# Spreading the layer norm and the first-layer product of the vertex features over the four steps of each edge trip

A Trainium2 kernel in raw Bass, reviewed for correctness before it was run.

## The reference

~~~python
import numpy as np
import jax
import jax.numpy as jnp
def _softmax(x, axis=-1):
    return jax.nn.softmax(x, axis=axis)
def _gelu(x):
    return jax.nn.gelu(x, approximate=True)
def _silu(x):
    return jax.nn.silu(x)
def _sigmoid(x):
    return jax.nn.sigmoid(x)
def _layernorm(x, axis=-1, eps=1e-05):
    m = jnp.mean(x, axis=axis, keepdims=True)
    v = jnp.var(x, axis=axis, keepdims=True)
    return (x - m) / jnp.sqrt(v + eps)
def _scatter_add(tgt, idx, src, axis=0):
    return tgt.at[idx].add(src)
def _segment_sum(src, seg, n):
    return jax.ops.segment_sum(src, seg, n)
kernel_name = 'mk_gnn_ffn_d1_gnn_r8_6e23d5'
def setup_inputs(seed: int=0):
    np.random.seed(seed)
    _w = jnp.asarray
    def _rec_inputs():
        import jax
        import jax.numpy as jnp
        _gk = jax.random.key(seed)
        x = -0.0002117 + 1 * jax.random.normal(jax.random.fold_in(_gk, 1), (6250, 256), jnp.float32)
        src = jax.random.randint(jax.random.fold_in(_gk, 2), (100000,), 0, 6250, jnp.int32)
        dst = jnp.minimum((6250 * jax.random.uniform(jax.random.fold_in(_gk, 3), (100000,)) ** 2.0).astype(jnp.int32), 49999)
        _o = jnp.argsort(dst, stable=True)
        src = src[_o]
        dst = dst[_o]
        edge_attr_256 = -6.47781e-05 + 0.999943 * jax.random.normal(jax.random.fold_in(_gk, 11), (100000, 256), jnp.float32)
        return (x, src, dst, edge_attr_256)
    x, src, dst, edge_attr_256 = _rec_inputs()
    def _L0_gnn_setup():
        import jax, jax.numpy as jnp
        import numpy as np
        N_VERTEX = 12500
        N_EDGE = 100000
        HIDDEN = 256
        key = jax.random.key(seed)
        ks = jax.random.split(key, 10)
        d = HIDDEN
        vertex_features = jax.random.normal(ks[0], (N_VERTEX, d), dtype=jnp.float32)
        edge_features = jax.random.normal(ks[1], (N_EDGE, d), dtype=jnp.float32)
        edge_index = jax.random.randint(ks[2], (2, N_EDGE), 0, N_VERTEX, dtype=jnp.int64)
        def lin(k, fan_in, fan_out):
            lim = 1.0 / np.sqrt(fan_in)
            kw, kb = jax.random.split(k)
            W = jax.random.uniform(kw, (fan_in, fan_out), minval=-lim, maxval=lim, dtype=jnp.float32)
            b = jax.random.uniform(kb, (fan_out,), minval=-lim, maxval=lim, dtype=jnp.float32)
            return (W, b)
        W1, b1 = lin(ks[3], 2 * d, d)
        W2, b2 = lin(ks[4], d, d)
        W3, b3 = lin(ks[5], d, d)
        return {'vertex_features': vertex_features, 'edge_features': edge_features, 'edge_index': edge_index, 'W1': W1, 'b1': b1, 'W2': W2, 'b2': b2, 'W3': W3, 'b3': b3}
    _L0_gnn_all = _L0_gnn_setup()
    _L0_gnn_in = {k: v for k, v in _L0_gnn_all.items() if k in ('W1', 'b1', 'W2', 'b2', 'W3', 'b3')}
    del _L0_gnn_all
    def _L0_ffn_setup():
        import jax, jax.numpy as jnp
        import numpy as np
        DIM = 256
        H = 8
        D = 64
        G = 64
        INNER = H * D
        SCALE = D ** (-0.5)
        key = jax.random.key(seed)
        ks = jax.random.split(key, 12)
        B, N = (4, 2048)
        x = jax.random.normal(ks[0], (B, N, DIM), dtype=jnp.float32)
        s = lambda fan_in: 1.0 / np.sqrt(fan_in)
        W_fx = jax.random.normal(ks[1], (DIM, INNER), dtype=jnp.float32) * s(DIM)
        b_fx = jnp.zeros((INNER,), dtype=jnp.float32)
        W_x = jax.random.normal(ks[2], (DIM, INNER), dtype=jnp.float32) * s(DIM)
        b_x = jnp.zeros((INNER,), dtype=jnp.float32)
        A = jax.random.normal(ks[3], (G, D), dtype=jnp.float32)
        Q, _ = jnp.linalg.qr(A.T)
        W_slice = Q[:, :G].astype(jnp.float32)
        b_slice = jnp.zeros((G,), dtype=jnp.float32)
        W_q = jax.random.normal(ks[4], (D, D), dtype=jnp.float32) * s(D)
        W_k = jax.random.normal(ks[5], (D, D), dtype=jnp.float32) * s(D)
        W_v = jax.random.normal(ks[6], (D, D), dtype=jnp.float32) * s(D)
        W_out = jax.random.normal(ks[7], (INNER, DIM), dtype=jnp.float32) * s(INNER)
        b_out = jnp.zeros((DIM,), dtype=jnp.float32)
        temperature = jnp.ones((1, H, 1, 1), dtype=jnp.float32) * 0.5
        return {'x': x, 'W_fx': W_fx, 'b_fx': b_fx, 'W_x': W_x, 'b_x': b_x, 'W_slice': W_slice, 'b_slice': b_slice, 'W_q': W_q, 'W_k': W_k, 'W_v': W_v, 'W_out': W_out, 'b_out': b_out, 'temperature': temperature}
    _L0_ffn_all = _L0_ffn_setup()
    _L0_ffn_in = {k: v for k, v in _L0_ffn_all.items() if k in ('W_fx', 'b_fx', 'W_x', 'b_x', 'W_slice', 'b_slice', 'W_q', 'W_k', 'W_v', 'W_out', 'b_out', 'temperature')}
    del _L0_ffn_all
    return {'x': x, 'src': src, 'dst': dst, 'edge_attr_256': edge_attr_256, 'L0_gnn_W1': _L0_gnn_in['W1'], 'L0_gnn_b1': _L0_gnn_in['b1'], 'L0_gnn_W2': _L0_gnn_in['W2'], 'L0_gnn_b2': _L0_gnn_in['b2'], 'L0_gnn_W3': _L0_gnn_in['W3'], 'L0_gnn_b3': _L0_gnn_in['b3'], 'L0_ffn_W_fx': _L0_ffn_in['W_fx'], 'L0_ffn_b_fx': _L0_ffn_in['b_fx'], 'L0_ffn_W_x': _L0_ffn_in['W_x'], 'L0_ffn_b_x': _L0_ffn_in['b_x'], 'L0_ffn_W_slice': _L0_ffn_in['W_slice'], 'L0_ffn_b_slice': _L0_ffn_in['b_slice'], 'L0_ffn_W_q': _L0_ffn_in['W_q'], 'L0_ffn_W_k': _L0_ffn_in['W_k'], 'L0_ffn_W_v': _L0_ffn_in['W_v'], 'L0_ffn_W_out': _L0_ffn_in['W_out'], 'L0_ffn_b_out': _L0_ffn_in['b_out'], 'L0_ffn_temperature': _L0_ffn_in['temperature']}
def reference(x, src, dst, edge_attr_256, L0_gnn_W1, L0_gnn_b1, L0_gnn_W2, L0_gnn_b2, L0_gnn_W3, L0_gnn_b3, L0_ffn_W_fx, L0_ffn_b_fx, L0_ffn_W_x, L0_ffn_b_x, L0_ffn_W_slice, L0_ffn_b_slice, L0_ffn_W_q, L0_ffn_W_k, L0_ffn_W_v, L0_ffn_W_out, L0_ffn_b_out, L0_ffn_temperature):
    import jax
    import jax.numpy as jnp
    def _L0_gnn_ref(vertex_features, edge_features, edge_index, W1, b1, W2, b2, W3, b3):
        import jax, jax.numpy as jnp
        import numpy as np
        N_VERTEX = 12500
        N_EDGE = 100000
        HIDDEN = 256
        num_vertex = vertex_features.shape[0]
        receivers_idx = edge_index[1]
        aggr = jax.ops.segment_sum(edge_features, receivers_idx, num_segments=num_vertex)
        collected = jnp.concatenate([vertex_features, aggr], axis=-1)
        h = jax.nn.relu(collected @ W1 + b1)
        h = jax.nn.relu(h @ W2 + b2)
        return h @ W3 + b3
    def _L0_ffn_ref(x, W_fx, b_fx, W_x, b_x, W_slice, b_slice, W_q, W_k, W_v, W_out, b_out, temperature):
        import jax, jax.numpy as jnp
        import numpy as np
        DIM = 256
        H = 8
        D = 64
        G = 64
        INNER = H * D
        SCALE = D ** (-0.5)
        B, N, _ = x.shape
        fx_mid = (x @ W_fx + b_fx).reshape(B, N, H, D).transpose(0, 2, 1, 3)
        x_mid = (x @ W_x + b_x).reshape(B, N, H, D).transpose(0, 2, 1, 3)
        temp = jnp.clip(temperature, 0.1, 5.0)
        slice_weights = jax.nn.softmax((x_mid @ W_slice + b_slice) / temp, axis=-1)
        slice_norm = slice_weights.sum(axis=2)
        slice_token = jnp.einsum('bhnc,bhng->bhgc', fx_mid, slice_weights)
        slice_token = slice_token / (slice_norm[..., None] + 1e-05)
        q = slice_token @ W_q
        k = slice_token @ W_k
        v = slice_token @ W_v
        attn = jax.nn.softmax(jnp.einsum('bhgc,bhkc->bhgk', q, k) * SCALE, axis=-1)
        out_slice = jnp.einsum('bhgk,bhkc->bhgc', attn, v)
        out_x = jnp.einsum('bhgc,bhng->bhnc', out_slice, slice_weights)
        out_x = out_x.transpose(0, 2, 1, 3).reshape(B, N, INNER)
        return out_x @ W_out + b_out
    edge_index = jnp.stack([src, dst])
    x = x + _L0_gnn_ref(_layernorm(x, axis=-1), edge_attr_256, edge_index, L0_gnn_W1, L0_gnn_b1, L0_gnn_W2, L0_gnn_b2, L0_gnn_W3, L0_gnn_b3)
    x = x + _L0_ffn_ref(_layernorm(x, axis=-1)[None], L0_ffn_W_fx, L0_ffn_b_fx, L0_ffn_W_x, L0_ffn_b_x, L0_ffn_W_slice, L0_ffn_b_slice, L0_ffn_W_q, L0_ffn_W_k, L0_ffn_W_v, L0_ffn_W_out, L0_ffn_b_out, L0_ffn_temperature)[0]
    return x
_drawn_inputs = setup_inputs
def setup_inputs(seed=0):
    import zlib
    import numpy as np
    out = dict(_drawn_inputs(seed))
    spreads = {'L0_ffn_b_fx': (0.0, 0.1),
     'L0_ffn_b_x': (0.0, 0.8),
     'L0_ffn_b_slice': (0.0, 2.0),
     'L0_ffn_b_out': (0.0, 0.1),
     'L0_ffn_temperature': (0.5, 0.6)}
    factors = {'L0_gnn_b1': 8.0,
     'L0_gnn_b2': 3.196,
     'L0_ffn_W_x': 8.0,
     'L0_ffn_W_slice': 8.0,
     'L0_ffn_W_q': 8.0,
     'L0_ffn_W_k': 8.0}
    for name, (base, spread) in spreads.items():
        noise = np.random.default_rng([zlib.crc32(name.encode()), seed]).standard_normal(out[name].shape)
        drawn = base * np.exp(spread * noise) if base else spread * noise
        out[name] = jnp.asarray(drawn.astype(out[name].dtype))
    for name, factor in factors.items():
        out[name] = (out[name] * factor).astype(out[name].dtype)
    return out
~~~

## The kernel before

This version passed the check below.

Parts that the change does not touch are left out, as marked.

~~~python
from contextlib import ExitStack
import concourse.bass as bass
from concourse import mybir
F32 = mybir.dt.float32
BF16 = mybir.dt.bfloat16
I32 = mybir.dt.int32
ALU = mybir.AluOpType
ACT = mybir.ActivationFunctionType
AX = mybir.AxisListType
P = 128
UNROLL = 4
WINDOW = 64
ROWS_PER_PART = 2
GROUP = P * ROWS_PER_PART
CHUNK_GROUPS = 4
SPLIT = 2
WHOLE = CHUNK_GROUPS - SPLIT
EPS_LN = 1e-5
EPS_NORM = 1e-5
CREDIT = 16
def past(t, n):
    return not isinstance(t, int) or t >= n
def before(t, n):
    return not isinstance(t, int) or t < n
def run_steps(eng, step, total, peel_front, loop_trips):
    first = peel_front * UNROLL
    for t in range(first):
# ... lines 28 to 33 left out
def build(nc, x, dst, edges, w1, b1, w2, b2, w3, b3, w_fx, b_fx, w_x, b_x, w_slice, b_slice,
          w_q, w_k, w_v, w_out, b_out, temperature, out):
    N, F = x.shape
    E = edges.shape[0]
    KF = F // P
    H = temperature.shape[1]
    D, G = w_slice.shape
    S = H * G
    PAIRS = S // P
    TILES = -(-N // P)
    NPAD = TILES * P
    LAST_ROWS = N - (TILES - 1) * P
    GROUPS = -(-E // GROUP)
    LAST_EDGES = E - (GROUPS - 1) * GROUP
    LAST_PARTS = LAST_EDGES // ROWS_PER_PART
    CHUNKS = -(-GROUPS // CHUNK_GROUPS)
    CHUNK_EDGES = CHUNK_GROUPS * GROUP
    FULL_CHUNKS = E // CHUNK_EDGES
    TAIL_GROUPS = GROUPS - FULL_CHUNKS * CHUNK_GROUPS
    EDGE_TRIPS = FULL_CHUNKS // UNROLL
    GTILES = -(-GROUPS // P)
    FULL_GTILES = GROUPS // P
    WIDE = 488
    WIDES = -(-(N + WINDOW) // WIDE)
    AGG = WIDE * WIDES
    SCALE = float(D) ** -0.5
    assert F == KF * P and P == 2 * G and D == G and S == 512 and AGG >= N + WINDOW
    assert LAST_EDGES % ROWS_PER_PART == 0 and 2 * EDGE_TRIPS == TILES - 1
    MLP_CHUNKS = (TILES - 1) // 4
    with ExitStack() as ctx:
        def sb(name, shape, dt=F32):
            return ctx.enter_context(nc.sbuf_tensor(name, shape, dt))
        def sem(name):
            return ctx.enter_context(nc.semaphore(name))
# ... lines 68 to 109 left out
        SPL = SPLIT * ROWS_PER_PART
        HOT = WHOLE * ROWS_PER_PART
# ... lines 112 to 168 left out
        ps = ctx.enter_context(nc.psum_tensor("ps", [P, 8, 512], F32))
# ... lines 170 to 253 left out
        def _(sp):
# ... lines 255 to 264 left out
            sp.dma_start(dst_i[whole:whole + 1, FULL_GTILES, LAST_EDGES:GROUP],
                         row[:, E - (GROUP - LAST_EDGES):E]).then_inc(dst_in, 16)
            def chunk(c, s, i):
                if past(c, UNROLL):
                    sp.wait_ge(sums_ready, c - UNROLL + 1)
# ... lines 270 to 273 left out
                else:
# ... lines 275 to 279 left out
                    sp.dma_start(ring[0:LAST_PARTS, s, TAIL_GROUPS - 1].rearrange("p k f -> p (k f)"),
                                 edges[e1:E, :].rearrange("(p k) f -> p (k f)",
                                                          k=ROWS_PER_PART)).then_inc(edge_in[s], 16)
                if s == 0 and before(c, FULL_CHUNKS - 1):
                    if past(c, UNROLL):
                        sp.wait_ge(x_in, i * 16)
                    sp.dma_start(tiles_of(i * 2, 2),
                                 x[bass.ds(i * (2 * P), 2 * P), :].rearrange("(t p) f -> p t f", p=P)
                                 ).then_inc(x_in, 16)
            run_steps(sp, chunk, CHUNKS, 1, EDGE_TRIPS - 1)
            sp.wait_ge(x_clear, 1)
            sp.dma_start(x_sb[0:LAST_ROWS, TILES - 1, :], x[(TILES - 1) * P:N, :]).then_inc(x_tail_in, 16)
            sp.wait_ge(edges_done, 1)
            far = sp.value_load(far_i[0:1, 0:1], min_val=0, max_val=1)
            def reload(g, parts):
                sp.wait_ge(gen_group, g + 1)
                rows = bass.ds(g * GROUP, parts * ROWS_PER_PART)
                sp.dma_start(ring[0:parts, 0, 0].rearrange("p k f -> p (k f)"),
                             edges[rows, :].rearrange("(p k) f -> p (k f)", k=ROWS_PER_PART)).then_inc(gen_e_in, 16)
# ... lines 299 to 308 left out
            sp.dma_start(w3_sb, w3.rearrange("(k p) n -> p k n", p=P)).then_inc(w23_in, 16)
            sp.wait_ge(h1x_ready, 2 * (EDGE_TRIPS + 1))
            sp.dma_start(wx, w_x.rearrange("(k p) n -> p k n", p=P)).then_inc(fold_in, 16)
            sp.dma_start(bx_col, b_x.rearrange("(j p) -> p j", p=P), allow_slow_non_contiguous=True).then_inc(fold_in, 16)
# ... lines 313 to 328 left out
            def store(t, s, i):
                if s % 2 == 1:
                    sp.wait_ge(y_ready, t + 1)
                    sp.dma_start(out[bass.ds((t - 1) * P, 2 * P), :].rearrange("(t p) f -> p t f", p=P),
                                 o_sb[:, s - 1:s + 1, :]).then_inc(y_out[s // 2], 16)
                elif isinstance(t, int) and t == TILES - 1:
                    sp.wait_ge(y_ready, TILES)
                    sp.dma_start(out[t * P:N, :], o_sb[0:LAST_ROWS, s, :]).then_inc(y_out[0], 16)
            run_steps(sp, store, TILES, 0, MLP_CHUNKS)
            sp.wait_ge(y_out[0], 16 * (MLP_CHUNKS + 1))
            sp.wait_ge(y_out[1], 16 * MLP_CHUNKS)
        @block.gpsimd
        def _(pool):
# ... lines 342 to 353 left out
            pool.memset(agg[:, 1, :], 0.0).then_inc(agg_clear, 1)
            pool.memset(x_sb[:, TILES - 1, :], 0.0).then_inc(x_clear, 1)
            pool.wait_ge(consts, 7)
            def rstd(mv, dest, n, ready, tiles_ready, step_sem, done, count):
                pool.wait_ge(ready, tiles_ready)
                pool.tensor_tensor(var_e[:, 0:n], mv, eps[:, 0:n], ALU.add).then_inc(step_sem, 1)
                pool.wait_ge(step_sem, count)
                pool.tensor_tensor(dest, var_e[:, 0:n], half[:, 0:n], ALU.pow).then_inc(done, 1)
            def ln_pair(i, n):
                rstd(mv1[:, 0:n, 1], rstd1[:, 0:n], n, mv1_ready, i * 2 + n, var1_ready, rstd1_ready, i + 1)
            def low_part(c, b, parts, rows):
                pool.wait_ge(rest_ready, c + 1)
                if past(c, 2):
                    pool.wait_ge(sums_ready, c - 1)
                v = rest[0:parts, b, 0:rows, :].rearrange("p k f -> p (k f)")
                pool.tensor_tensor(low[0:parts, b, 0:rows, :].rearrange("p k f -> p (k f)"), v, upper(v),
                                   ALU.subtract).then_inc(low_ready, 1)
            def chunk(c, s, i):
                if before(c, FULL_CHUNKS - 2):
                    low_part(c + 2, s % 2, P, SPL)
                elif c == FULL_CHUNKS - 2:
                    low_part(c + 2, s % 2, LAST_PARTS, (TAIL_GROUPS - WHOLE) * ROWS_PER_PART)
                if s == 0 and before(c, FULL_CHUNKS - 1):
                    ln_pair(i, 2)
            low_part(0, 0, P, SPL)
            low_part(1, 1, P, SPL)
            run_steps(pool, chunk, CHUNKS, 0, EDGE_TRIPS - 1)
            ln_pair(EDGE_TRIPS, 1)
            pool.wait_ge(h1x_ready, 2 * (EDGE_TRIPS + 1))
            pool.memset(blk_s, 0.0).then_inc(blk_clear, 1)
            pool.wait_ge(edges_done, 2)
            pool.wait_ge(b3_in, 16)
            def add_b3(i, n):
                pool.tensor_tensor(tiles_of(i * 4, n), tiles_of(i * 4, n),
                                   b3_bc.unsqueeze(1).broadcast_to([P, n, F]), ALU.add).then_inc(xb3_ready, 1)
            def rstd_chunk(i, n):
                rstd(mv4[:, 0:n, 1], rstd2[:, bass.ds(i * 4, n)], n, mv2_ready, i * 4 + n, var2_ready,
                     rstd2_ready, i + 1)
            add_b3(0, 4)
            add_b3(1, 4)
            rstd_chunk(0, 4)
            with pool.Fori(1, MLP_CHUNKS - 1) as i:
                add_b3(i + 1, 4)
                pool.wait_ge(rstd2_ready, i)
# ... lines 398 to 405 left out
            def soft_step(t, s, i):
                if past(t, 1) and before(t, TILES + 1):
                    pool.wait_ge(sw_ready, t)
                    pool.wait_ge(sw_summed, t)
                    pool.tensor_tensor(sw_sum, sw_sum, soft[:, (s - 1) % UNROLL, :], ALU.add).then_inc(sw_summed, 1)
                if before(t, TILES):
                    pool.wait_ge(max_ready, t + 1)
                    v = soft[:, s, :].rearrange("p (h g) -> p h g", h=H)
                    pool.tensor_tensor(v, v, mx[:, s, :].unsqueeze(2).broadcast_to([P, H, G]),
                                       ALU.subtract).then_inc(shifted, 1)
            run_steps(pool, soft_step, TILES + 1, 1, (TILES - 1) // UNROLL - 1)
            pool.wait_ge(sw_tp, TILES)
            pool.wait_ge(sw_summed, TILES + 1)
            pool.memset(v_blk, 0.0).then_inc(att_clear, 1)
            pool.memset(a_blk, 0.0).then_inc(att_clear, 1)
            pool.wait_ge(late_in, 16 * 9)
            pool.wait_ge(att_t, 8)
            def residual(t, s, i):
                if past(t, UNROLL):
                    pool.wait_ge(y_ready, t - UNROLL + 1)
                pool.tensor_tensor(xo[:, s, :], x_sb[:, bass.ds(t, 1), :].rearrange("p a f -> p (a f)"),
                                   bout_bc, ALU.add).then_inc(xo_ready, 1)
            run_steps(pool, residual, TILES, 1, MLP_CHUNKS - 1)
        @block.scalar
        def _(act):
            act.dma_start(w1a_sb[:, :, :], w1[0:F, :].rearrange("(k p) n -> p k n", p=P)).then_inc(mlp_in, 16)
            act.dma_start(b1_sb[:, :], b1.rearrange("(m p) -> p m", p=P), allow_slow_non_contiguous=True).then_inc(mlp_in, 16)
            act.dma_start(b2_sb[:, :], b2.rearrange("(m p) -> p m", p=P), allow_slow_non_contiguous=True).then_inc(mlp_in, 16)
            act.wait_ge(mlp_in, 16 * 3)
            def ln_pair(i, n):
                act.wait_ge(ln_tp, i + 1)
                act.activation(ln_t[:, :, 0:n * P], ps[:, 4, :].rearrange("p (k c) -> p k c", k=KF)[:, :, 0:n * P],
                               ACT.Copy).then_inc(ln_t_ready, 1)
                act.wait_ge(h1x_psum, i + 1)
                for m in range(KF):
                    act.activation(h1x[:, m, bass.ds(i * 2 * P, n * P)], ps[:, 5, m * 256:m * 256 + n * P],
                                   ACT.Identity, bias=b1_sb[:, m:m + 1]).then_inc(h1x_ready, 1)
            with act.Fori(0, EDGE_TRIPS) as i:
                ln_pair(i, 2)
            ln_pair(EDGE_TRIPS, 1)
            def relus(i, cols):
                act.wait_ge(h1_sum, i + 1)
                act.activation(h1_t[:, :, 0:cols], h1_t[:, :, 0:cols], ACT.Relu).then_inc(h1_ready, 1)
                act.wait_ge(l2_psum, i + 1)
                for m in range(KF):
                    act.activation(h2_t[:, m, 0:cols], ps[:, 2 + m, 0:cols], ACT.Relu,
                                   bias=b2_sb[:, m:m + 1]).then_inc(h2_ready, 1)
            with act.Fori(0, MLP_CHUNKS) as i:
                relus(i, 4 * P)
            relus(MLP_CHUNKS, P)
            def copy_xn_t(t, b):
                act.wait_ge(tp_ready, t + 1)
                act.activation(xn_t[:, b], ps[:, 2 + b, 0:2 * P].rearrange("p (k n) -> p k n", k=KF),
                               ACT.Copy).then_inc(xn_t_ready, 1)
            def soft_step(t, s, i):
                if past(t, 3):
                    act.wait_ge(sw_tp, t - 2)
                    act.activation(sw_t[:, :, bass.ds((t - 3) * P, P)],
                                   ps[:, 6 + (s - 3) % 2, :].rearrange("p (j n) -> p j n", j=PAIRS),
                                   ACT.Copy).then_inc(sw_t_ready, 1)
                if before(t, TILES - 1):
                    if past(t, 1):
                        act.wait_ge(logits_ready, t)
                    copy_xn_t(t + 1, (s + 1) % 2)
                if before(t, TILES):
                    act.wait_ge(shifted, t + 1)
                    act.activation(soft[:, s, :], soft[:, s, :], ACT.Exp).then_inc(exp_ready, 1)
            copy_xn_t(0, 0)
            run_steps(act, soft_step, TILES + 3, 2, (TILES - 1) // UNROLL - 2)
            act.wait_ge(att_clear, 1)
            act.wait_ge(att_t, 4)
# ... lines 477 to 479 left out
            def stage_step(t, s, i):
                if past(t, UNROLL):
                    act.wait_ge(y_psum, t - UNROLL + 1)
                act.activation(stage[:, s, :].rearrange("p (j n) -> p j n", j=PAIRS),
                               sw_t[:, :, bass.ds(t * P, P)], ACT.Copy).then_inc(staged, 1)
            act.wait_ge(att_t, 8)
            run_steps(act, stage_step, TILES, 1, MLP_CHUNKS - 1)
        @block.vector
        def _(dve):
# ... lines 489 to 498 left out
            for t in range(GTILES):
                n = then(dve.tensor_scalar(rel_g[:, t, :], dst_f[:, t, :], base_col[:, t:t + 1], None, ALU.subtract))
            dve.wait_ge(prep_v, n)
            dve.wait_ge(prep_v, then(dve.tensor_reduce(far_col[:, :], rel_g, AX.X, ALU.max)))
            then(dve.tensor_reduce(far_one[:, :], far_col[:, :], AX.X, ALU.max))
            dve.wait_ge(prep_t, 1)
            for k in range(ROWS_PER_PART):
                for t in range(GTILES):
                    n = min(P, CHUNKS * CHUNK_GROUPS - t * P)
                    then(dve.tensor_copy(rel[:, t * P:t * P + n, k], ps[:, 6 + k, t * P:t * P + n]))
            dve.wait_ge(prep_t, 2)
# ... lines 510 to 513 left out
            dve.wait_ge(agg_clear, 2)
            dve.wait_ge(consts, 7)
            dve.tensor_scalar(row_ok[:, :], row_no[:, :], float(LAST_ROWS), None, ALU.is_lt).then_inc(groups_added, CREDIT)
            base_regs = [dve.alloc_register(f"base{n}") for n in range(UNROLL * CHUNK_GROUPS)]
            base_of = [None] * len(base_regs)
            def one_hot(dest, c, first, n, done):
                where = rel[:, bass.ds(c * CHUNK_GROUPS + first, n), :].rearrange("p g k -> p (g k)")
                shape = [P, n * ROWS_PER_PART, WINDOW]
                dve.tensor_tensor(dest, iota_w[:, :].unsqueeze(1).broadcast_to(shape),
                                  where.unsqueeze(2).broadcast_to(shape), ALU.is_equal).then_inc(done, 1)
            def hot_whole(c, b):
                one_hot(hot_f[:, b], c, 0, WHOLE, hot_ready)
            def hot_parts(c, b):
                one_hot(hot_b[:, b], c, WHOLE, SPLIT, hot_ready)
            def c_buf(s):
                return s % 2
            def split_rest(c, s, i, parts, rows, loads):
                dve.wait_ge(edge_in[s], i * 16 + loads * 16)
                v = ring[0:parts, s, WHOLE:, :, :].rearrange("p g k f -> p (g k f)")[:, 0:rows * F]
                dve.tensor_tensor(rest[0:parts, c_buf(s), 0:rows, :].rearrange("p k f -> p (k f)"), v, upper(v),
                                  ALU.subtract).then_inc(rest_ready, 1)
            def norm_stats(i, n):
                for a in range(n):
                    dve.bn_stats(bn6[:, a, :], x_sb[:, bass.ds(i * 2 + a, 1), :].rearrange("p a f -> p (a f)")
                                 ).then_inc(bn_done, 1)
                dve.wait_ge(bn_done, i * 2 + n)
                dve.tensor_copy(carrier[:, :], bn6[:, 0, 0:1])
                for a in range(n):
                    dve.bn_aggr(mv1[:, a, :], bn6[:, a, :]).then_inc(mv1_ready, 1)
            def norm_rows(i, n):
                dve.wait_ge(rstd1_ready, i + 1)
                for a in range(n):
                    dve.tensor_scalar(xn[:, a, :], x_sb[:, bass.ds(i * 2 + a, 1), :].rearrange("p a f -> p (a f)"),
                                      mv1[:, a, 0:1], rstd1[:, a:a + 1], ALU.subtract, ALU.mult).then_inc(xn1_ready, 1)
            def chunk(c, s, i):
                if s == 0:
                    dve.load(base_regs, base_i[0:1, bass.ds(i * (UNROLL * CHUNK_GROUPS), UNROLL * CHUNK_GROUPS)])
                    for n, r in enumerate(base_regs):
                        base_of[n] = dve.snap(r, min_val=0, max_val=N)
                dve.wait_ge(sums_ready, c + 1)
                ahead = []
                if before(c, FULL_CHUNKS - 2):
                    trip = i if s < 2 else i + 1
                    ahead.append(lambda: split_rest(c + 2, (s + 2) % UNROLL, trip, P, SPL, 1))
                elif c == FULL_CHUNKS - 2:
                    ahead.append(lambda: split_rest(c + 2, (s + 2) % UNROLL, (c + 2) // UNROLL, LAST_PARTS,
                                                    (TAIL_GROUPS - WHOLE) * ROWS_PER_PART, 2))
                if before(c, CHUNKS - 2):
                    ahead.append(lambda: hot_whole(c + 2, s % 2))
                    ahead.append(lambda: hot_parts(c + 2, s % 2))
                for g in range(CHUNK_GROUPS if before(c, FULL_CHUNKS) else TAIL_GROUPS):
                    dve.wait_ge(groups_added, c * CHUNK_GROUPS + (CREDIT + g))
                    win = agg[:, :, bass.ds(base_of[s * CHUNK_GROUPS + g], WINDOW)]
                    dve.tensor_tensor(win, win, ps[:, s, g * P:(g + 1) * P].rearrange("p (h n) -> p h n", h=KF),
                                      ALU.add).then_inc(groups_added, 1)
                    if ahead:
                        ahead.pop(0)()
                if before(c, FULL_CHUNKS - 1):
                    if s == 0:
                        dve.wait_ge(x_in, i * 16 + 16)
                        norm_stats(i, 2)
                    if s == 1:
                        norm_rows(i, 2)
            for c in range(2):
                hot_whole(c, c)
                split_rest(c, c, 0, P, SPL, 1)
                hot_parts(c, c)
            run_steps(dve, chunk, CHUNKS, 0, EDGE_TRIPS - 1)
            dve.wait_ge(x_tail_in, 16)
            norm_stats(EDGE_TRIPS, 1)
            norm_rows(EDGE_TRIPS, 1)
            dve.wait_ge(groups_added, CREDIT + GROUPS)
            dve.drain().then_inc(edges_done, 1)
            far = dve.value_load(far_i[0:1, 0:1], min_val=0, max_val=1)
            with dve.If(far > 0):
                for n in range(512 // WINDOW):
                    dve.tensor_scalar(g_iota[:, n * WINDOW:(n + 1) * WINDOW], iota_w[:, :], float(n * WINDOW), None,
                                      ALU.add).then_inc(gen_v, 1)
                dve.wait_ge(gen_v, 8)
                dve.drain().then_inc(gen_group, 1)
                PER_GROUP = 3 + WIDES
                def far_group(g, parts):
                    step = g * PER_GROUP + 8
                    dve.wait_ge(gen_d_in, g * 16 + 16)
                    dve.tensor_copy(g_abs[0:parts, :], g_dst[0:parts, :]).then_inc(gen_v, 1)
                    dve.tensor_scalar(g_cov[0:parts, :], rel[0:parts, bass.ds(g, 1), :].rearrange("p g k -> p (g k)"),
                                      float(WINDOW), float(4 * AGG), ALU.is_lt, ALU.mult).then_inc(gen_v, 1)
                    dve.wait_ge(gen_v, step + 2)
                    dve.tensor_tensor(g_abs[0:parts, :], g_abs[0:parts, :], g_cov[0:parts, :], ALU.add).then_inc(gen_v, 1)
                    for w in range(WIDES):
                        dve.wait_ge(gen_v, step + (3 + w))
                        dve.tensor_scalar(g_win[0:parts, :], g_abs[0:parts, :], float(w * WIDE), None,
                                          ALU.subtract).then_inc(gen_v, 1)
                        dve.wait_ge(gen_v, step + (4 + w))
                        for k in range(ROWS_PER_PART):
# ... lines 609 to 620 left out
            def add_h1(i, cols):
                dve.wait_ge(l1_psum, i + 1)
                dve.tensor_tensor(h1_t[:, :, 0:cols], ps[:, 0:2, 0:cols], h1x[:, :, bass.ds(i * 4 * P, cols)],
                                  ALU.add).then_inc(h1_sum, 1)
            def residual(i, n):
                if past(i, 1):
                    dve.wait_ge(var2_ready, i)
                dve.wait_ge(xb3_ready, i + 1)
# ... lines 629 to 634 left out
                for a in range(n):
                    dve.bn_stats(bn6[:, a, :], x_sb[:, bass.ds(i * 4 + a, 1), :].rearrange("p a f -> p (a f)")
                                 ).then_inc(bn2_done, 1)
                dve.wait_ge(bn2_done, i * 4 + n)
                dve.tensor_copy(carrier[:, :], bn6[:, 0, 0:1])
                for a in range(n):
                    dve.bn_aggr(mv4[:, a, :], bn6[:, a, :]).then_inc(mv2_ready, 1)
                dve.wait_ge(mv2_ready, i * 4 + n)
                dve.tensor_copy(mean2[:, bass.ds(i * 4, n)], mv4[:, 0:n, 0]).then_inc(mean2_ready, 1)
            def heads(v):
                return v.rearrange("p (h g) -> p h g", h=H)
            folded = [0]
            def fold_step(ins):
                ins.then_inc(fold_v, 1)
                folded[0] += 1
                return folded[0]
            dve.wait_ge(h1x_ready, 2 * (EDGE_TRIPS + 1))
            add_h1(0, 4 * P)
            dve.wait_ge(fold_in, 16 * 6)
# ... lines 654 to 666 left out
            for k in range(KF):
                fold_step(dve.tensor_tensor(heads(wc[:, k, :]), heads(ps[:, 6 + k, :]), inv_all, ALU.mult))
            add_h1(MLP_CHUNKS, P)
            residual(MLP_CHUNKS - 1, 4)
            dve.wait_ge(fold_t, 3)
            dve.wait_ge(fold_v, fold_step(dve.tensor_tensor(heads(c_bc), heads(ps[:, 6, :]),
                                                            bsl_bc.unsqueeze(1).broadcast_to([P, H, G]), ALU.add)))
            dve.wait_ge(fold_v, fold_step(dve.tensor_tensor(heads(c_bc), heads(c_bc), inv_all, ALU.mult)))
            residual(MLP_CHUNKS, 1)
            dve.wait_ge(rstd2_ready, MLP_CHUNKS + 1)
# ... lines 677 to 682 left out
            def soft_step(t, s, i):
                if before(t, TILES - 1):
                    normalise(t + 1, (s + 1) % UNROLL)
                if past(t, 1):
# ... lines 687 to 692 left out
                    if isinstance(t, int) and t == TILES:
                        dve.tensor_scalar(rc[:, r, :], rc[:, r, :], row_ok[:, 0:1], None, ALU.mult).then_inc(recip_ready, 1)
                        dve.wait_ge(recip_ready, t + 1)
                    dve.tensor_tensor(heads(soft[:, r, :]), heads(soft[:, r, :]),
                                      rc[:, r, :].unsqueeze(2).broadcast_to([P, H, G]), ALU.mult).then_inc(sw_ready, 1)
                if before(t, TILES):
                    dve.wait_ge(logits_ready, t + 1)
# ... lines 700 to 719 left out
            att_step(dve.tensor_scalar(rnorm, norm, EPS_NORM, None, ALU.add))
            n = att_step(dve.tensor_tensor(nb, bfx_bc, norm.unsqueeze(2).broadcast_to([P, PAIRS, D]), ALU.mult))
            dve.wait_ge(att_v, n)
            n = att_step(dve.reciprocal(rnorm, rnorm))
# ... lines 724 to 728 left out
            dve.wait_ge(att_v, n)
            att_step(dve.tensor_tensor(tok, tok, rnorm.unsqueeze(2).broadcast_to([P, PAIRS, D]), ALU.mult))
            dve.wait_ge(att_t, 3)
            att_step(dve.tensor_copy(tok_t[0:D, :], ps[0:D, 2, :]))
# ... lines 733 to 743 left out
            dve.wait_ge(biased, TILES + 1)
            att_step(dve.tensor_tensor(at3, sp3, att_mx[0:G, :].unsqueeze(2).broadcast_to([G, H, G]), ALU.subtract))
            dve.wait_ge(att_t, 6)
            att_step(dve.tensor_copy(vw, ps[:, 4:6, :].rearrange("p b (j f) -> p (b j) f", f=F)))
# ... lines 748 to 751 left out
            dve.wait_ge(att_v, n)
            att_step(dve.tensor_tensor(at3, at3, att_rc[0:G, :].unsqueeze(2).broadcast_to([G, H, G]), ALU.mult))
            dve.wait_ge(att_t, 7)
            ap = ps[:, 6, 0:PAIRS * G].rearrange("p (j g) -> p j g", j=PAIRS)
# ... lines 756 to 760 left out
            def finish(t, s, i):
                dve.wait_ge(y_psum, t + 1)
                dve.wait_ge(xo_ready, t + 1)
                if past(t, UNROLL):
                    dve.wait_ge(y_out[s // 2], i * 16)
                dve.tensor_tensor(o_sb[:, s, :], ps[:, s, 0:F], xo[:, s, :], ALU.add).then_inc(y_ready, 1)
            run_steps(dve, finish, TILES, 1, MLP_CHUNKS - 1)
        @block.tensor
        def _(pe):
            mm = nc.tensor.matmul
            tr = nc.tensor.transpose
            pe.wait_ge(consts, 7)
# ... lines 773 to 784 left out
            def chunk(c, s, i):
                pe.wait_ge(hot_ready, c * 2 + 2)
                if before(c, FULL_CHUNKS):
                    pe.wait_ge(edge_in[s], i * 16 + 16)
                else:
                    pe.wait_ge(edge_in[s], i * 16 + 32)
                pe.wait_ge(groups_added, c * CHUNK_GROUPS + (CREDIT - (UNROLL - 1) * CHUNK_GROUPS))
                groups = CHUNK_GROUPS if before(c, FULL_CHUNKS) else TAIL_GROUPS
                for g in range(groups):
                    parts = P if before(c, FULL_CHUNKS) or g < groups - 1 else LAST_PARTS
                    if g == WHOLE:
                        pe.wait_ge(low_ready, c + 1)
                    for h in range(KF):
                        cols = slice(h * P, (h + 1) * P)
                        terms = []
                        if g < WHOLE:
                            for k in range(ROWS_PER_PART):
                                terms.append((ring[0:parts, s, g, k, cols],
                                              hot_f[0:parts, s % 2, g * ROWS_PER_PART + k, :]))
                        else:
                            for k in range(ROWS_PER_PART):
                                n = (g - WHOLE) * ROWS_PER_PART + k
                                for v in (upper(ring[0:parts, s, g, k, cols]), upper(rest[0:parts, s % 2, n, cols]),
                                          low[0:parts, s % 2, n, cols]):
                                    terms.append((v, hot_b[0:parts, s % 2, n, :]))
                        for n, (v, hot) in enumerate(terms):
                            last = mm(ps[:, s, g * P + h * WINDOW:g * P + (h + 1) * WINDOW], lhsT=v, rhs=hot,
                                      start=(n == 0), stop=(n == len(terms) - 1))
                last.then_inc(sums_ready, 1)
                if before(c, FULL_CHUNKS - 1):
                    if s == 2:
                        ln_transposes(i, 2)
                    if s == 3:
                        first_layer_x(i, 2)
            def ln_transposes(i, n):
                pe.wait_ge(xn1_ready, i * 2 + n)
                for a in range(n):
                    for k in range(KF):
                        last = tr(ps[:, 4, k * 256 + a * P:k * 256 + (a + 1) * P], xn[:, a, k * P:(k + 1) * P],
                                  ident[:, :])
                last.then_inc(ln_tp, 1)
            def first_layer_x(i, n):
                pe.wait_ge(ln_t_ready, i + 1)
                for m in range(KF):
                    for k in range(KF):
                        last = mm(ps[:, 5, m * 256:m * 256 + n * P], lhsT=w1a_sb[:, k, m * P:(m + 1) * P],
                                  rhs=ln_t[:, k, 0:n * P], start=(k == 0), stop=(k == KF - 1))
                last.then_inc(h1x_psum, 1)
            run_steps(pe, chunk, CHUNKS, 0, EDGE_TRIPS)
            ln_transposes(EDGE_TRIPS, 1)
            first_layer_x(EDGE_TRIPS, 1)
            pe.wait_ge(edges_done, 1)
            far = pe.value_load(far_i[0:1, 0:1], min_val=0, max_val=1)
            def far_group(g, parts):
                pe.wait_ge(gen_e_in, g * 16 + 16)
                for w in range(WIDES):
                    pe.wait_ge(gen_hot, g * (2 * WIDES) + (2 * w + 2))
                    for h in range(KF):
                        for k in range(ROWS_PER_PART):
                            last = mm(ps[:, h, 0:WIDE], lhsT=ring[0:parts, 0, 0, k, h * P:(h + 1) * P],
                                      rhs=g_hot[0:parts, k, 0:WIDE], start=(k == 0), stop=(k == ROWS_PER_PART - 1))
                    last.then_inc(gen_sums, 1)
            with pe.If(far > 0):
                with pe.Fori(0, GROUPS - 1) as g:
                    far_group(g, P)
                far_group(GROUPS - 1, LAST_PARTS)
            pe.wait_ge(edges_done, 2)
            def layer1(i, cols):
                for m in range(KF):
                    for k in range(KF):
                        last = mm(ps[:, m, 0:cols], lhsT=w1b_sb[:, k, m * P:(m + 1) * P],
                                  rhs=agg[:, k, bass.ds(i * 4 * P, cols)], start=(k == 0), stop=(k == KF - 1))
                last.then_inc(l1_psum, 1)
            def layer2(i, cols):
                pe.wait_ge(h1_ready, i + 1)
                for m in range(KF):
                    for k in range(KF):
                        last = mm(ps[:, 2 + m, 0:cols], lhsT=w2_sb[:, k, m * P:(m + 1) * P],
                                  rhs=h1_t[:, k, 0:cols], start=(k == 0), stop=(k == KF - 1))
                last.then_inc(l2_psum, 1)
            def layer3(i, n):
                pe.wait_ge(h2_ready, i * 2 + 2)
                if past(i, 1):
                    pe.wait_ge(x2_ready, i)
                for a in range(n):
                    for k in range(KF):
                        last = mm(ps[:, 4 + a // 2, (a % 2) * F:(a % 2 + 1) * F],
                                  lhsT=h2_t[:, k, a * P:(a + 1) * P], rhs=w3_sb[:, k, :],
                                  start=(k == 0), stop=(k == KF - 1))
# ... lines 874 to 890 left out
            for j in range(PAIRS):
                for k in range(KF):
                    last = mm(ps[:, 6 + k, j * P:(j + 1) * P], lhsT=wx_t[:, k, j, :], rhs=blk_s, start=True, stop=True)
            last.then_inc(fold_t, 1)
            layer2(MLP_CHUNKS - 1, 4 * P)
            layer1(MLP_CHUNKS, P)
            pe.wait_ge(fold_v, 7)
            for j in range(PAIRS):
                last = mm(ps[:, 6, j * P:(j + 1) * P], lhsT=bx_rep[:, j, :], rhs=blk_s, start=True, stop=True)
            last.then_inc(fold_t, 1)
            layer3(MLP_CHUNKS - 1, 4)
            layer2(MLP_CHUNKS, P)
            layer3(MLP_CHUNKS, 1)
            def tp_rows(t, s):
                pe.wait_ge(xn2_ready, t + 1)
                for k in range(KF):
                    last = tr(ps[:, 2 + s % 2, k * P:(k + 1) * P], xn[:, s, k * P:(k + 1) * P], ident[:, :])
                last.then_inc(tp_ready, 1)
            def soft_step(t, s, i):
                r = (s - 3) % UNROLL
                if past(t, 3):
                    pe.wait_ge(sw_ready, t - 2)
                    for k in range(KF):
                        last = mm(ps[:, 4 + k, :], lhsT=xn[:, r, k * P:(k + 1) * P], rhs=soft[:, r, :],
                                  start=isinstance(t, int) and t == 3, stop=isinstance(t, int) and t == TILES + 2)
                    last.then_inc(xn_used, 1)
                if before(t, TILES):
                    pe.wait_ge(xn_t_ready, t + 1)
                    if past(t, 2):
                        pe.wait_ge(biased, t - 1)
                    for k in range(KF):
                        last = mm(ps[:, s % 2, :], lhsT=xn_t[:, s % 2, k, :], rhs=wc[:, k, :],
                                  start=(k == 0), stop=(k == KF - 1))
                    last.then_inc(logits_ready, 1)
                if past(t, 3):
                    if past(t, 5):
                        pe.wait_ge(sw_t_ready, t - 4)
                    for j in range(PAIRS):
# ... lines 929 to 952 left out
            mm(ps[0:D, 1, :], lhsT=wk_sb[0:D, :], rhs=tok_t[0:D, :], start=True, stop=True)
            mm(ps[:, 3, :], lhsT=wv2_sb[0:D, :], rhs=tok_t[0:D, :], start=True, stop=True).then_inc(att_t, 1)
            pe.wait_ge(att_a, 1)
            pe.wait_ge(att_v, 10)
# ... lines 957 to 984 left out
_INS = ['x', 'dst', 'edge_attr_256', 'L0_gnn_W1', 'L0_gnn_b1', 'L0_gnn_W2', 'L0_gnn_b2', 'L0_gnn_W3', 'L0_gnn_b3',
        'L0_ffn_W_fx', 'L0_ffn_b_fx', 'L0_ffn_W_x', 'L0_ffn_b_x', 'L0_ffn_W_slice', 'L0_ffn_b_slice',
        'L0_ffn_W_q', 'L0_ffn_W_k', 'L0_ffn_W_v', 'L0_ffn_W_out', 'L0_ffn_b_out', 'L0_ffn_temperature']
def kernel(**inputs):
# ... lines 989 to 993 left out
    args = [nc.dram_tensor(n, a.shape, mybir.dt.from_np(a.dtype), kind="ExternalInput").ap()
            for n, a in arrays.items()]
    out = nc.dram_tensor("result", inputs['x'].shape, F32, kind="ExternalOutput").ap()
# ... lines 997 to 999 left out
~~~

## The change

The change evens out the vertex-feature work that is interleaved with the edge aggregation. VectorE now handles one tile's statistics or normalised rows per chunk, and GpSimd computes the reciprocal deviations one step later. TensorE takes up a pair's transposes and its two first-layer halves in the following trip, one piece per chunk. `h1x_psum` now counts halves, so ScalarE can evacuate each half as soon as it is finished.

~~~diff
--- before.py
+++ after.py
@@ -372,9 +372,9 @@
                 if before(c, FULL_CHUNKS - 2):
                     low_part(c + 2, s % 2, P, SPL)
                 elif c == FULL_CHUNKS - 2:
                     low_part(c + 2, s % 2, LAST_PARTS, (TAIL_GROUPS - WHOLE) * ROWS_PER_PART)
-                if s == 0 and before(c, FULL_CHUNKS - 1):
+                if s == 1 and before(c, FULL_CHUNKS - 1):
                     ln_pair(i, 2)
             low_part(0, 0, P, SPL)
             low_part(1, 1, P, SPL)
             run_steps(pool, chunk, CHUNKS, 0, EDGE_TRIPS - 1)
@@ -435,10 +435,10 @@
             def ln_pair(i, n):
                 act.wait_ge(ln_tp, i + 1)
                 act.activation(ln_t[:, :, 0:n * P], ps[:, 4, :].rearrange("p (k c) -> p k c", k=KF)[:, :, 0:n * P],
                                ACT.Copy).then_inc(ln_t_ready, 1)
-                act.wait_ge(h1x_psum, i + 1)
                 for m in range(KF):
+                    act.wait_ge(h1x_psum, i * 2 + (m + 1))
                     act.activation(h1x[:, m, bass.ds(i * 2 * P, n * P)], ps[:, 5, m * 256:m * 256 + n * P],
                                    ACT.Identity, bias=b1_sb[:, m:m + 1]).then_inc(h1x_ready, 1)
             with act.Fori(0, EDGE_TRIPS) as i:
                 ln_pair(i, 2)
@@ -531,21 +531,20 @@
                 dve.wait_ge(edge_in[s], i * 16 + loads * 16)
                 v = ring[0:parts, s, WHOLE:, :, :].rearrange("p g k f -> p (g k f)")[:, 0:rows * F]
                 dve.tensor_tensor(rest[0:parts, c_buf(s), 0:rows, :].rearrange("p k f -> p (k f)"), v, upper(v),
                                   ALU.subtract).then_inc(rest_ready, 1)
-            def norm_stats(i, n):
-                for a in range(n):
-                    dve.bn_stats(bn6[:, a, :], x_sb[:, bass.ds(i * 2 + a, 1), :].rearrange("p a f -> p (a f)")
-                                 ).then_inc(bn_done, 1)
+            def norm_stats(i, a):
+                dve.bn_stats(bn6[:, a, :], x_sb[:, bass.ds(i * 2 + a, 1), :].rearrange("p a f -> p (a f)")
+                             ).then_inc(bn_done, 1)
+            def norm_sums(i, n):
                 dve.wait_ge(bn_done, i * 2 + n)
                 dve.tensor_copy(carrier[:, :], bn6[:, 0, 0:1])
                 for a in range(n):
                     dve.bn_aggr(mv1[:, a, :], bn6[:, a, :]).then_inc(mv1_ready, 1)
-            def norm_rows(i, n):
+            def norm_rows(i, a):
                 dve.wait_ge(rstd1_ready, i + 1)
-                for a in range(n):
-                    dve.tensor_scalar(xn[:, a, :], x_sb[:, bass.ds(i * 2 + a, 1), :].rearrange("p a f -> p (a f)"),
-                                      mv1[:, a, 0:1], rstd1[:, a:a + 1], ALU.subtract, ALU.mult).then_inc(xn1_ready, 1)
+                dve.tensor_scalar(xn[:, a, :], x_sb[:, bass.ds(i * 2 + a, 1), :].rearrange("p a f -> p (a f)"),
+                                  mv1[:, a, 0:1], rstd1[:, a:a + 1], ALU.subtract, ALU.mult).then_inc(xn1_ready, 1)
             def chunk(c, s, i):
                 if s == 0:
                     dve.load(base_regs, base_i[0:1, bass.ds(i * (UNROLL * CHUNK_GROUPS), UNROLL * CHUNK_GROUPS)])
                     for n, r in enumerate(base_regs):
@@ -570,19 +569,23 @@
                         ahead.pop(0)()
                 if before(c, FULL_CHUNKS - 1):
                     if s == 0:
                         dve.wait_ge(x_in, i * 16 + 16)
-                        norm_stats(i, 2)
+                    if s < 2:
+                        norm_stats(i, s)
                     if s == 1:
-                        norm_rows(i, 2)
+                        norm_sums(i, 2)
+                    if s >= 2:
+                        norm_rows(i, s - 2)
             for c in range(2):
                 hot_whole(c, c)
                 split_rest(c, c, 0, P, SPL, 1)
                 hot_parts(c, c)
             run_steps(dve, chunk, CHUNKS, 0, EDGE_TRIPS - 1)
             dve.wait_ge(x_tail_in, 16)
-            norm_stats(EDGE_TRIPS, 1)
-            norm_rows(EDGE_TRIPS, 1)
+            norm_stats(EDGE_TRIPS, 0)
+            norm_sums(EDGE_TRIPS, 1)
+            norm_rows(EDGE_TRIPS, 0)
             dve.wait_ge(groups_added, CREDIT + GROUPS)
             dve.drain().then_inc(edges_done, 1)
             far = dve.value_load(far_i[0:1, 0:1], min_val=0, max_val=1)
             with dve.If(far > 0):
@@ -810,30 +813,32 @@
                         for n, (v, hot) in enumerate(terms):
                             last = mm(ps[:, s, g * P + h * WINDOW:g * P + (h + 1) * WINDOW], lhsT=v, rhs=hot,
                                       start=(n == 0), stop=(n == len(terms) - 1))
                 last.then_inc(sums_ready, 1)
-                if before(c, FULL_CHUNKS - 1):
-                    if s == 2:
-                        ln_transposes(i, 2)
-                    if s == 3:
-                        first_layer_x(i, 2)
+                if past(c, UNROLL):
+                    if s == 0:
+                        ln_transposes(i - 1, 2)
+                    if s == 1 or s == 2:
+                        first_layer_x(i - 1, 2, s - 1)
             def ln_transposes(i, n):
                 pe.wait_ge(xn1_ready, i * 2 + n)
                 for a in range(n):
                     for k in range(KF):
                         last = tr(ps[:, 4, k * 256 + a * P:k * 256 + (a + 1) * P], xn[:, a, k * P:(k + 1) * P],
                                   ident[:, :])
                 last.then_inc(ln_tp, 1)
-            def first_layer_x(i, n):
+            def first_layer_x(i, n, m):
                 pe.wait_ge(ln_t_ready, i + 1)
-                for m in range(KF):
-                    for k in range(KF):
-                        last = mm(ps[:, 5, m * 256:m * 256 + n * P], lhsT=w1a_sb[:, k, m * P:(m + 1) * P],
-                                  rhs=ln_t[:, k, 0:n * P], start=(k == 0), stop=(k == KF - 1))
+                for k in range(KF):
+                    last = mm(ps[:, 5, m * 256:m * 256 + n * P], lhsT=w1a_sb[:, k, m * P:(m + 1) * P],
+                              rhs=ln_t[:, k, 0:n * P], start=(k == 0), stop=(k == KF - 1))
                 last.then_inc(h1x_psum, 1)
-            run_steps(pe, chunk, CHUNKS, 0, EDGE_TRIPS)
+            run_steps(pe, chunk, CHUNKS, 1, EDGE_TRIPS - 1)
+            first_layer_x(EDGE_TRIPS - 1, 2, 0)
+            first_layer_x(EDGE_TRIPS - 1, 2, 1)
             ln_transposes(EDGE_TRIPS, 1)
-            first_layer_x(EDGE_TRIPS, 1)
+            for m in range(KF):
+                first_layer_x(EDGE_TRIPS, 1, m)
             pe.wait_ge(edges_done, 1)
             far = pe.value_load(far_i[0:1, 0:1], min_val=0, max_val=1)
             def far_group(g, parts):
                 pe.wait_ge(gen_e_in, g * 16 + 16)
~~~

## The check

The check is the build for the chip, then a run in the instruction-level simulator with its race detector on. The run must end, and the outputs must be finite and agree with the reference within bounds. The ways it can end:

A. it passes
B. a data race: two accesses to the same memory (SBUF, PSUM or DRAM) that nothing orders, a PSUM bank conflict among them
C. a semaphore race: a wait that different increments can meet, or an increment or clear that is not ordered with a wait and can change what the wait sees
D. deadlock or hang: instructions wait on each other for ever, whether the build finds the cycle, the simulator stops, or the run times out
E. NaN or inf turns up in an output or on the way
F. wrong values: finite, but they differ from the reference by more than the check allows
G. a read of memory that was never written or still holds another tile's data, or an access out of bounds
H. the build refuses the kernel: no space, an operand or instruction that the hardware rules do not allow, or a check of the builder such as low-precision accumulation
I. the chip stops the program with an error

## The review, before the run

Sizes: E = 100000 gives GROUPS = 391, CHUNKS = 98, FULL_CHUNKS = 97, TAIL_GROUPS = 3 and EDGE_TRIPS = 24. The steps are c = 0..97. Chunk 96 has s = 0, i = 24 and chunk 97 has s = 1, i = 24.

**VectorE and GpSimd**
- `bn_done` rises once at s = 0 and once at s = 1, which makes 48 in 24 trips. The tail makes 49, matching `i * 2 + n`. Safe.
- GpSimd's `ln_pair(i, 2)` at s = 1 waits for `mv1_ready` 2i+2, which VectorE raises at the end of its own s = 1 step. `norm_rows` then waits for `rstd1_ready` i+1 at s = 2. There is no cycle, since the `low_part` that feeds PE's chunk c comes from GpSimd step c-2.
- `xn` reuse: `norm_rows(i+1, 0)` runs after `sums_ready` of chunk 4(i+1)+2. PE raises that after `ln_transposes(i)` in chunk 4(i+1). Safe, and the tail tile is covered the same way by `sums_ready` 98.
- `mv1`, `rstd1` and `bn6` are overwritten only after their readers. Safe.

**PE against ScalarE, banks 4 and 5**
- Bank 4 and `ln_t`: `ln_transposes(i+1)` follows `first_layer_x(i)`, which waited for `ln_t_ready`. Safe.
- Bank 5 across pairs: `first_layer_x(i+1, ..)` waits for `ln_t_ready` i+2, which ScalarE raises after its reads of pair i. Safe.
- Bank 5 within a pair: after half 0, ScalarE reads `ps[:, 5, 0:256]`. One chunk later PE writes `ps[:, 5, 256:512]` in the same bank. PE's only wait there is `ln_t_ready`, already met, and no chunk wait depends on ScalarE's read. The old code wrote both halves before ScalarE read either, so this is a new unordered bank sharing. The Trainium skill's PSUM page says TensorE writing while another engine reads the same bank and quadrant is a collision even at disjoint columns.

**The end of the PE sequence (least trusted)**
`run_steps(pe, chunk, CHUNKS, 1, EDGE_TRIPS - 1)` peels chunks 0–3, loops i = 1..23 and then runs chunks 96 and 97.
- The loop completes pairs 0..22, so `h1x_psum` = 46.
- Chunk 96 calls `ln_transposes(23, 2)`.
- Chunk 97 has s = 1 and `past(c, UNROLL)` is true, so it calls `first_layer_x(23, 2, 0)`. The count becomes 47.
- The code after the loop calls `first_layer_x(EDGE_TRIPS - 1, 2, 0)` again, making 48. It then calls half 1, making 49.
- The tail tile gives 50 and 51, while ScalarE's last wait is 24*2+2 = 50.

Half 0 of pair 23 is therefore computed twice, and every later count is one too high.
- ScalarE, pair 23, m = 0 is released at 47 and reads `ps[:, 5, 0:256]`. PE goes straight on to rewrite those bytes; nothing holds it back.
- m = 1 waits for 48, which the duplicate supplies. ScalarE reads `ps[:, 5, 256:512]` while the real half 1 is still to be written.
- The tail tile, m = 0, waits for 49, which pair 23's half 1 supplies. The read of `ps[:, 5, 0:128]` is not ordered after the tail's product.

These are same-byte, unordered PE-write/ScalarE-read pairs on bank 5, close together in time as well. Without a detector they could leave stale features in the last tiles.

**Other outcomes**
- Waits are met early rather than late, so there is no hang. `h1x_ready` still reaches 50.
- All `h1x_psum` increments come from PE in program order, so no semaphore race.
- Bank 5 holds finite old data, so no NaN is expected. Shapes are legal, and `i - 1` is an ordinary loop expression.

Chances: A 2%, B 89%, C 2%, D 1%, E 0%, F 5%, G 1%, H 0%, I 0%.

Forecast: B

## The result

The version failed with a data race.

~~~text
PsumBankConflict: PSUM bank conflict (core 0): PE WRITE(ps) and the earlier Activation READ(ps) both use PSUM bank 5, partitions 0-31, and nothing orders them: the earlier instruction is Activation instruction #5 and engine PE is only synchronized with Activation instructions through #4. Two engines may not access one 2048-byte PSUM bank within the same 32-partition quadrant at the same time, reads included and whether or not their bytes overlap (here partitions 0-127 on Activation and 0-127 on PE): the bank is one single-ported RAM per partition and the hardware does not arbitrate. On trn2 the NEFF runs to completion and NRT reports TRAINIUM_NC_ERROR_TYPE_PSUM_COLLISION (NRT_EXEC_COMPLETED_WITH_ERR, code 1004), a colliding read can return corrupted data and a colliding Activation or DVE write is mostly dropped; measured for every pairing of a PE write, an Activation read or write and a DVE read or write in one block, clean across quadrants and across banks. Order the two with a semaphore wait, or put them on different banks. (neuron-cc's scheduler fences such pairs, in a pass concourse does not run; Tile serializes the accesses to each PSUM bank.)
Prior Instruction I-524 : ACT Activation out=[dt.float32@big_set:R[Activation_tmp_522][[25232, 128], [1, 256]]] in=[dt.float32@ps_set+2560:[[4096, 128], [1, 256]], dt.float32@b1_sb_set:[[2, 128], [1, 1]], 1, 0] func=ActivationFunctionType.Identity  update:S[h1x_ready]++1
Current Instruction I-2467 :  PE Matmult wait:S[ln_t_ready]>=R[PE_PE_run_steps_fori_2303_i_snap_2306] out=[dt.float32@ps_set+2816:[[4096, 128], [1, 256]]] in=[dt.float32@ln_t_set:[[512, 128], [1, 256]], dt.float32@w1a_sb_set+128:[[512, 128], [1, 128]]] start_tensor_calc=True stop_tensor_calc=False tile_size=(128, 128) tile_position=(0, 0) 
~~~

## The repair

A later version passed the same check. Against the failing version:

~~~diff
--- before.py
+++ after.py
@@ -821,25 +821,27 @@
                         first_layer_x(i - 1, 2, s - 1)
             def ln_transposes(i, n):
                 pe.wait_ge(xn1_ready, i * 2 + n)
                 for a in range(n):
                     for k in range(KF):
                         last = tr(ps[:, 4, k * 256 + a * P:k * 256 + (a + 1) * P], xn[:, a, k * P:(k + 1) * P],
                                   ident[:, :])
                 last.then_inc(ln_tp, 1)
             def first_layer_x(i, n, m):
-                pe.wait_ge(ln_t_ready, i + 1)
+                if m == 0:
+                    pe.wait_ge(ln_t_ready, i + 1)
+                else:
+                    pe.wait_ge(h1x_ready, i * 2 + 1)
                 for k in range(KF):
                     last = mm(ps[:, 5, m * 256:m * 256 + n * P], lhsT=w1a_sb[:, k, m * P:(m + 1) * P],
                               rhs=ln_t[:, k, 0:n * P], start=(k == 0), stop=(k == KF - 1))
                 last.then_inc(h1x_psum, 1)
             run_steps(pe, chunk, CHUNKS, 1, EDGE_TRIPS - 1)
-            first_layer_x(EDGE_TRIPS - 1, 2, 0)
             first_layer_x(EDGE_TRIPS - 1, 2, 1)
             ln_transposes(EDGE_TRIPS, 1)
             for m in range(KF):
                 first_layer_x(EDGE_TRIPS, 1, m)
             pe.wait_ge(edges_done, 1)
             far = pe.value_load(far_i[0:1, 0:1], min_val=0, max_val=1)
             def far_group(g, parts):
                 pe.wait_ge(gen_e_in, g * 16 + 16)
                 for w in range(WIDES):
~~~

## Which parts matter

Each of these was run through the same check:

- only the part of the repair at lines 830 to 830 (from `pe.wait_ge(ln_t_ready, i + 1)`) of the failing version: failed with a data race ("PsumBankConflict: PSUM bank conflict (core 0): Activation READ(ps) and the earlier PE WRITE(ps) both use PSUM bank 5, partitions 0-31, and nothing orders them: the earlier instruction is PE instruction #3328 and engine Activation is only synchronized with PE instructions through #3327. Two engines may not access one 2048-byte PSUM bank within the same 32-partition quadrant at the same time, reads included and whether or not their bytes overlap (here partitions 0-127 on PE and 0-127 on Activation): the bank is one single-ported RAM per partition and the h")
- only the part of the repair at lines 836 to 836 (from `first_layer_x(EDGE_TRIPS - 1, 2, 0)`) of the failing version: failed with a data race, as before

## Why

Two places let TensorE write PSUM bank 5 while nothing orders it against ScalarE's read of that bank. Either one fails the check.

**Within a pair.** Before the change, PE wrote both halves of bank 5 and raised `h1x_psum` once, and ScalarE read only after that. After the change, `last.then_inc(h1x_psum, 1)` fires per half. ScalarE, at `act.wait_ge(h1x_psum, i * 2 + (m + 1))`, reads columns 0–255 once half 0 is done. In pairs 0 to 22, PE writes columns 256–511 one chunk later. PE's only wait on ScalarE there is `pe.wait_ge(ln_t_ready, i + 1)`, which the earlier `ACT.Copy` raises and half 0 had already consumed. Before that write, nothing on PE waits for the pair's first `Identity` activation.

The tool message shows this pair:
- The ScalarE read starts at `ps_set+2560`, which is 5 * 512: bank 5, column 0, half 0.
- The PE write starts at `ps_set+2816`, column 256 of bank 5: half 1, with `start_tensor_calc=True`, so k = 0. Its wait is on `ln_t_ready`, with a register from PE's `run_steps` loop.

The numbering fits pair 0 if DMAs count, waits do not, and counting starts at one. Three `act.dma_start` calls come first, the `Copy` of `ln_pair(0, 2)` is fourth and its first `Identity` is fifth. PE is ordered through #4, the `Copy`, and not #5. Half 1 of pair 0 would then be written in chunk 6, where s = 2 and i = 1.

**At the end.** GROUPS is 391, so CHUNKS is 98 and EDGE_TRIPS is 24. The loop trips i = 1..23 complete pairs 0..22, so `h1x_psum` is 46. Chunk 97 has s = 1 and already computes half 0 of pair 23, making 47. The line `first_layer_x(EDGE_TRIPS - 1, 2, 0)` computes it again. Count 47 releases ScalarE's read of columns 0–255 while PE goes straight on to rewrite them. Every later count is also one too high.

**The repair.** The first part makes half 1 wait at `pe.wait_ge(h1x_ready, i * 2 + 1)`. `h1x_ready` rises twice per pair, so 2i + 1 means that ScalarE has finished reading half 0 of pair i. Dropping the `ln_t_ready` wait for half 1 loses nothing, because half 0 waited for it earlier on PE. The second part deletes the duplicate call, so the counts match again.

The partial runs show that both parts are needed. With the wait alone, the run failed on a ScalarE read against PE #3328, with ScalarE ordered only through #3327. Adjacent numbers fit the duplicate's first matmul right after the matmul that raises 47. With the deletion alone, it failed with a data race as before.

Both parts cure rather than silence. One adds a real dependency between the two accesses, and the other removes a redundant write and a wrong count. The VectorE and GpSimd changes are untouched by the repair and have nothing to do with the fault.

The evidence does not settle the counting rule behind "instruction #5". It also does not show whether the extra count would have given wrong values, since each run stopped at the first conflict.

## On a chip

It could do harm on a chip: the Trainium skill's PSUM page says that a TensorE write and a ScalarE read of one bank and quadrant at the same time raise `PSUM_COLLISION`, disjoint columns included, and that the read mostly returns wrong data. The duplicate product at the end is a likely place by the code, since PE rewrites the columns straight after releasing ScalarE's read. Within pairs 0 to 22 a chunk's matmuls lie between the halves; in pair 23 and the tail tile no chunk does. No run shows whether the accesses would overlap in time.

## The review in hindsight

The forecast was right, and both faults were named with their lines. The deciding step was asking what orders half 1's write after ScalarE's read of half 0, and finding "PE's only wait there is `ln_t_ready`, already met, and no chunk wait depends on ScalarE's read". The comparison with the old order, in which both halves were written before either was read, showed why the hazard was new.

The count at the end (46 after the loop, 47 in chunk 97, 48 from the duplicate) was also right. The run with only the new wait in `first_layer_x` agrees with it.

The review did not say which fault would be reported first. It gave the least trust to "The end of the PE sequence", which was at fault too, but the first report came from the half-1 write inside the loop. That hazard recurs on every pair from the first, so it comes up long before the tail.

## What to carry to other kernels

When one completion signal for a whole PSUM bank is split into one per part, the consumer can start reading while the producer still has parts to write, so check what orders each later write after the consumer's read. Check this by bank and 32-partition quadrant, not by column, because disjoint columns of one bank still collide. When work is moved into a later trip of a software-pipelined loop, list which pieces the peeled last steps already do before writing the epilogue, and add up the semaphore to its final value against the last wait.
